# A change to a kernel

A Trainium2 kernel in raw Bass. Each change is traced through the code before it is run; then its result is given, and at the end why.

## The inputs

From the reference program:

~~~python
kernel_name = 'mk_conv_preact_d2_conv_nchw192_r2_d7508c'
~~~

The reference program's inputs, by name, type and shape:

~~~text
x: float32 [8, 96, 48, 48]
L0_conv_in_proj_w: float32 [384, 96]
L0_conv_conv_w: float32 [192, 1, 3, 3]
L0_conv_conv_b: float32 [192]
L0_conv_x_proj_w: float32 [4, 44, 192]
L0_conv_dt_w: float32 [4, 192, 12]
L0_conv_dt_b: float32 [4, 192]
L0_conv_A_logs: float32 [768, 16]
L0_conv_Ds: float32 [768]
L0_conv_ln_w: float32 [192]
L0_conv_ln_b: float32 [192]
L0_conv_out_proj_w: float32 [96, 192]
L1_conv_w_qkv: float32 [288, 96]
L1_conv_w_dw: float32 [288, 1, 3, 3]
L1_conv_w_proj: float32 [96, 96]
~~~

## The kernel

This version passes the check below. Parts that the changes do not touch are left out, as marked.

~~~python
from contextlib import ExitStack
import numpy as np
import concourse.bass as bass
from concourse import mybir
F32 = mybir.dt.float32
BF16 = mybir.dt.bfloat16
ALU = mybir.AluOpType
ACT = mybir.ActivationFunctionType
C, H, W = 96, 48, 48
L = H * W
HL = L // 2
DI, DA, DB = 192, 128, 64
K, N, R = 4, 16, 12
PC = 384
NPC = L // PC
SC = 2 * PC
NG = DI // 32
TG = 4
SPT = L // SC
# ... lines 20 to 23 left out
NT = NG * TG
YP = L // 16
HEADS, HD = 8, 12
HG = 4
# ... lines 28 to 33 stand in the diff
PADW = W + 2
# ... lines 35 to 41 stand in the diff
COPY_O, DEN_MM, DEN_LN, DEN_EXP, DIVIDE, PROJ_MM, PROJ_EV, RESIDUAL = 1, 2, 2, 3, 5, 7, 7, 8
JOBS = 3
JOB_START = (3, 10, 14)
ACT_STAGES = {"abs": 0, "relu": 0, "exp": 1, "ln": 2, "d0": 4, "u0": 5, "d1": 6, "u1": 7}
DVE_STAGES = {"add": 3, "times_u": 4, "d_rest": 5, "u_rest": 6, "d2": 7, "u2": 8}
ACT_JOBS = sorted((JOB_START[j] + t, j, i, n) for j in range(JOBS) for i, (n, t) in enumerate(ACT_STAGES.items()))
DVE_JOBS = sorted((JOB_START[j] + t, j, i, n) for j in range(JOBS) for i, (n, t) in enumerate(DVE_STAGES.items()))
# ... lines 49 to 55 stand in the diff
        order += scores[:2]
        if prev and t == DEN_MM:
            order.append(("den", 0))
        if prev and t == PROJ_MM:
            order.append(("proj", 0))
# ... lines 61 to 67 stand in the diff
    def mark(self, ins):
        ins.then_inc(self.sem, 1)
        self.n += 1
        return self.n
    def wait(self, n=None):
        self.engine.wait_ge(self.sem, self.base + (self.n if n is None else n))
    def link(self, ins):
        self.mark(ins)
        self.wait()
    def end(self):
        assert self.n == self.count, (self.n, self.count)
def build(nc, NB, a, out):
    ctx = ExitStack()
    with ctx:
        def sb(name, shape, dt=F32):
            return ctx.enter_context(nc.sbuf_tensor(name, shape, dt))
        def sem(name):
            return ctx.enter_context(nc.semaphore(name))
# ... lines 86 to 93 stand in the diff
        skip = [sb("skip_a", [128, K]), sb("skip_b", [128, K])]
        skip_sum = [sb("skip_sum_a", [128, 1]), sb("skip_sum_b", [128, 1])]
        ln_w = [sb("ln_w_a", [128, 1]), sb("ln_w_b", [128, 1])]
# ... lines 97 to 99 left out
        qkv_taps = sb("qkv_taps", [C, 27])
# ... lines 101 to 105 left out
        head_ones = sb("head_ones", [C, C])
# ... lines 107 to 111 left out
        dts = sb("dts", [128, L])
        rep = sb("rep", [128, 2 * (SPT + 1) * SC])
        st_buf = sb("st_buf", [128, 2 * L])
        rings = sb("rings", [128, 9 * PC])
        hc_buf = sb("hc_buf", [128, 2 * L])
        y_acc = sb("y_acc", [128, NT * YP])
        job_buf = sb("job_buf", [128, 10 * PC])
# ... lines 119 to 127 left out
        ut_b = u_buf[:, L + HL:2 * L]
        xin = st_buf[0:C, L:2 * L]
        bc_stage = st_buf[:, 0:L]
        pads = [hc_buf[:, 0:PADL], rings[:, 0:PAD2]]
# ... lines 132 to 139 left out
        h_ring = [rings[:, (7 + i) * PC:(8 + i) * PC] for i in range(2)]
        hc = [hc_buf[:, i * L:(i + 1) * L] for i in range(2)]
        y = [st_buf[:, 0:L], st_buf[:, L:L + HL]]
        yt = [hc_buf[:, 0:L], hc_buf[:, L:2 * L]]
        rstd = y_acc[:, 0:L]
        sq = [[rings[:, (2 * i + t) * PC:(2 * i + t + 1) * PC] for t in range(2)] for i in range(2)]
# ... lines 146 to 153 stand in the diff
        q_ring = qp_buf[:, :].rearrange("p (s h l) -> p s h l", s=NS, h=HG)
        probs = [probs_buf[:, i * PC:(i + 1) * PC] for i in range(2 * HG)]
        v_cols = v_buf[:, :].rearrange("p (m d) -> p m d", d=13)
        att_o, att_r, att_n = (att_buf[:, i * PC:(i + 1) * PC] for i in range(3))
        ps = ctx.enter_context(nc.psum_tensor("ps", [128, 8, 512], F32))
        BANK_U, BANK_Y, BANK_PV = (2, 3), 4, 7
        bc_dram = nc.dram_tensor("bc_scratch", [128, L], F32).ap()
        xn_dram = nc.dram_tensor("xn_scratch", [C, L], F32).ap()
        part_dram = nc.dram_tensor("part_scratch", [2, NG, 6, 32, L], BF16).ap()
# ... lines 163 to 172 stand in the diff
        passed = {e.engine: sem(f"passed_{n}") for n, e in (("act", nc.scalar), ("dve", nc.vector),
                                                            ("pool", nc.gpsimd), ("sp", nc.sync))}
        part_stored = [sem(f"part_stored{i}") for i in range(2)]
        st_loaded = [sem(f"st_loaded{i}") for i in range(2)]
        rep_loaded = [sem(f"rep_loaded{i}") for i in range(SPT)]
        ks_loaded = [sem(f"ks_loaded{i}") for i in range(SPT)]
        def piece(c):
            return slice(c * PC, (c + 1) * PC)
        def bank(i, p=128, n=PC):
            return ps[0:p, i, 0:n]
        def rows(c):
            hf = c // (NPC // 2)
            return slice(64 * hf, 64 * hf + 64), piece(c % (NPC // 2))
        def square(ap):
            return ap.rearrange("p (h w) -> p h w", w=W)
        def swapped(ap):
            return ap.rearrange("p (h w) -> p w h", w=W)
        def window(pad, tap, n=H):
            dy, dx = divmod(tap, 3)
# ... lines 192 to 197 stand in the diff
            slot = j * (SPT + 1) + (i - kk) % (SPT + 1)
            return rep[:, slot * SC:(slot + 1) * SC]
# ... lines 200 to 207 stand in the diff
                 (qkv_w, "qkv_wT"), (qkv_taps, "qkv_taps"), (proj_w, "proj_wT"),
                 (pick_channel, "pick_channel"), (sum_states, "sum_states"), (group_mean, "group_mean"),
                 (mean192, "mean192"), (head_ones, "head_ones"), (ident, "ident"), (pick_den, "pick_den")]
# ... lines 211 to 229 left out
        def _(sp):
            for dst, name in loads:
                sp.dma_start(dst[:, :], a[name]).then_inc(s["w_loaded"], 16)
            def load_st(kk, g):
                for q in range(2):
                    src = part_dram[kk % 2, g, 3 * q:3 * q + 3, :, :].rearrange("s d l -> (s d) l")
                    sp.dma_start(st[g % 2][q], src).then_inc(st_loaded[g % 2], 16)
            def load_rep(kk, i):
# ... lines 238 to 244 stand in the diff
                for j in range(16):
                    rows8 = y_dram[kk // 2, 8 * 2 * TG * q:8 * 2 * TG * (q + 1), j * YP:(j + 1) * YP]
                    src = y_acc[8 * j:8 * j + 8, 2 * TG * YP * q:2 * TG * YP * (q + 1)]
                    sp.dma_start(rows8.rearrange("(t d) r -> d t r", d=8),
                                 src.rearrange("p (t r) -> p t r", r=YP)).then_inc(s["y_stored"], 16)
            def store_job(b, kk, q, j):
                BI = (b * K + kk) * NS + q
                sp.wait_ge(s["job_dve"], BI * ND + place(DVE_JOBS, j, "u2"))
                for g in range(4):
                    src = jobs_p[j % 2][32 * g:32 * g + 32, :, :]
                    if j < 2:
                        group, col = g, (2 * q + j) * PC
                    else:
                        group, col = 4 + g % 2, (g // 2) * HL + q * PC
                    dst = part_dram[kk % 2, group, :, :, col:col + PC].rearrange("r d l -> d r l")
                    sp.dma_start(dst, src).then_inc(part_stored[j % 2], 16)
            def load_keys(hg, c):
                for t in range(TERMS):
                    src = qk_dram[1, t % 3, hg * HG * HD:(hg + 1) * HG * HD, c * SC:(c + 1) * SC]\
                        .rearrange("(h d) l -> d h l", d=HD)
                    sp.dma_start(k_parts[t * HD:(t + 1) * HD, :, c * SC:(c + 1) * SC], src)\
                      .then_inc(ks_loaded[c], 16)
            def load_queries(i):
                hg, n = divmod(i, NPC)
                for t in range(TERMS):
                    src = qk_dram[0, t // 3, hg * HG * HD:(hg + 1) * HG * HD, piece(n)]\
                        .rearrange("(h d) l -> d h l", d=HD)
                    sp.dma_start(q_ring[t * HD:(t + 1) * HD, i % NS, :, :], src).then_inc(s["qs_loaded"], 16)
# ... lines 273 to 275 left out
            def stretch(b, kk, q, ab):
                kidx, i = b * K + kk, kk * NS + q
                prep = kk + 1 < K and b is not None
# ... lines 279 to 310 left out
                elif prep:
                    for c in range(1, SPT):
                        sp.wait_ge(s["hc_ready"], (kidx + 1) * (2 * DSTEPS) - 2 * (SPT - c))
                        load_rep(kk + 1, c)
                    sp.wait_ge(s["ubc"], (kidx + 1) * (2 * DSTEPS))
                    sp.wait_ge(part_stored[0], (kidx + 2) * NS * 128)
# ... lines 317 to 325 stand in the diff
                sp.wait_ge(s["xd_ev"], (b + 1) * NPC)
                apart(sp)
                sp.dma_start(bc_dram, bc_stage).then_inc(s["bc_stored"], 16)
                sp.wait_ge(s["bc_stored"], 16 * (b + 1))
                apart(sp)
                for i in range(SPT):
# ... lines 332 to 341 left out
            def directions(b, ab):
                for kk in range(K):
                    kidx = b * K + kk
                    if kk + 1 == K:
                        sp.dma_start(xn, xn_dram).then_inc(s["xn_loaded"], 16)
# ... lines 347 to 360 left out
            def back(b):
                sp.wait_ge(s["y_stored"], (b + 1) * (2 * NS * 256))
                apart(sp)
                sp.dma_start(y[0], y_dram[0, 0:DA, :]).then_inc(s["y_loaded"], 16)
                sp.dma_start(yt[0], y_dram[1, 0:DA, :]).then_inc(s["y_loaded"], 16)
                for hf in range(2):
                    p = slice(64 * hf, 64 * hf + 64)
                    sp.dma_start(y[1][p, :], y_dram[0, DA:DI, hf * HL:(hf + 1) * HL]).then_inc(s["y_loaded"], 16)
                    sp.dma_start(yt[1][p, :], y_dram[1, DA:DI, :]).then_inc(s["y_loaded"], 16)
                sp.dma_start(xres[:, :], a["x"][bass.ds(b, 1), :, :].rearrange("b c l -> (b c) l"))\
                  .then_inc(s["xr_loaded"], 16)
                for t in range(2):
                    sp.wait_ge(s["a_s3"], b * 2 + t + 1)
                    for r in range(3):
# ... lines 375 to 384 stand in the diff
                        load_queries(i + 1)
                    if i + 1 == NPC:
                        for c in range(SPT):
# ... lines 388 to 390 left out
        @block.gpsimd
        def _(pool):
# ... lines 393 to 398 stand in the diff
                    def stretch(q, first):
                        for x in range(2 * BODY):
                            X = kidx * (2 * DSTEPS) + q * (2 * BODY) + x
                            tile, v = divmod(x, 2 * SPT)
                            cols = piece(natural(kk, v))
# ... lines 404 to 411 left out
            def back(b):
                pool.wait_ge(s["y_summed"], b + 1)
                apart(pool)
                pool.memset(qkv_pads[0], 0.0)
                pool.memset(qkv_pads[1], 0.0)
# ... lines 417 to 422 stand in the diff
        @block.scalar
        def _(act):
            act.wait_ge(s["w_loaded"], W_LOADED)
            act.activation(a_cols[:, :], a_cols[:, :], ACT.Exp).then_inc(s["const_set"], 1)
# ... lines 427 to 430 left out
            def group_std(b, t):
                act.wait_ge(s["gn_var"], b * 2 + t + 1)
                act.activation(gn[:, 2:3], ps[0:C, 6, 0:1], ACT.Sqrt, bias=gn_eps[0:C, :]).then_inc(s["gn_std"], 1)
            def job_stage(kidx, k, q, j, name, bk, first):
                BI = kidx * NS + q
                d, m = jobs_f[j % 2]
                bias = dt_bias[j // 2][:, k:k + 1]
# ... lines 438 to 456 left out
                elif name in ("d0", "u0"):
# ... lines 458 to 462 left out
                    r, src = (0, d) if name == "d0" else (3, m)
                    ins = act.copy(jobs_p[j % 2][:, r, :], src)
                else:
                    dve_done("d_rest" if name == "d1" else "u_rest")
                    r, src = (1, d) if name == "d1" else (4, m)
                    ins = act.copy(jobs_p[j % 2][:, r, :], src)
                ins.then_inc(s["job_act"], 1)
            def stretch(b, kk, q, first, ab, scan=True):
# ... lines 471 to 477 stand in the diff
                    if scan:
                        n = kidx * DSTEPS + q * BODY + t
# ... lines 480 to 486 left out
                    for p in range(PER_STEP * t, PER_STEP * (t + 1) if att else 0):
# ... lines 488 to 490 left out
                        act.wait_ge(s["s_done"], f * PIECES + (p + 1))
                        act.activation(probs[(m % 2) * HG + h], bank(slots["score", p]), ACT.Exp, scale=SCALE)\
                            .then_inc(s["exp_done"], 1)
# ... lines 494 to 499 left out
            def leftover(f, t, den_bank, proj_bank):
                if t == DEN_LN:
                    act.wait_ge(s["den_done"], f)
                    act.activation(att_r, bank(den_bank), ACT.Ln, scale=NEAR_1).then_inc(s["den_act"], 1)
                if t == DEN_EXP:
                    act.wait_ge(s["den_act"], f * 2 - 1)
                    act.activation(att_r, att_r, ACT.Exp, scale=-1.0).then_inc(s["den_act"], 1)
                if t == PROJ_EV:
                    act.wait_ge(s["pj_done"], f)
                    act.copy(att_r[0:C, :], bank(proj_bank, C)).then_inc(s["pj_ev"], 1)
# ... lines 510 to 512 left out
            def front(b):
                chain = Chain(act, s["act_chain"], b, ACT_CHAIN)
                group_std(b, 0)
                act.wait_ge(s["pads_zero"], b + 1)
                for c in range(NPC):
                    act.wait_ge(s["inp_mm"], b * NPC + c + 1)
                    act.copy(pad_rows(pads[0], 1 + 8 * c), square(bank(2 * (c % 2))))
                    part, _ = rows(c)
                    src = square(ps[part, 2 * (c % 2) + 1, 0:PC])
                    if c == 2:
                        act.copy(pad_rows(pads[1][64:128, :], 0, 1), src[:, 7:8, :])
# ... lines 524 to 531 stand in the diff
                    for wh in range(2):
                        dst = ut_b[64 * wh:64 * wh + 64, :].rearrange("p (w h) -> p w h", h=H)
                        src = square(u[1][64 * hh:64 * hh + 64, :])[:, :, 24 * wh:24 * wh + 24]
                        ins = act.copy(dst[:, :, 24 * hh:24 * hh + 24], src.rearrange("p h w -> p w h"))
                chain.wait()
# ... lines 537 to 544 stand in the diff
                apart(act)
                def first_jobs(q, first):
                    for when, j, _, name in ACT_JOBS:
# ... lines 548 to 554 left out
            def back(b):
                for c in range(NPC + 1):
                    if c < NPC:
# ... lines 558 to 560 left out
                        part, cols = rows(c)
                        act.activation(sq[c % 2][0], y[0][:, piece(c)], ACT.Square)
                        act.activation(sq[c % 2][1][part, :], y[1][part, cols], ACT.Square).then_inc(s["ln_sq"], 1)
# ... lines 564 to 567 left out
                for j in range(3):
                    act.wait_ge(s["ln_log"], b * NPC + 2 * j + 2)
                    x = rstd[:, 2 * j * PC:(2 * j + 2) * PC]
                    act.activation(x, x, ACT.Exp, scale=-0.5).then_inc(s["ln_rstd"], 1)
                for c in range(NPC):
# ... lines 573 to 575 left out
                    part, _ = rows(c)
                    j = 4 + 2 * (c % 2)
                    act.activation(zg[c % 2][0], bank(j), ACT.Gelu)
                    act.activation(zg[c % 2][1][part, :], ps[part, j + 1, 0:PC], ACT.Gelu).then_inc(s["z_act"], 1)
                group_std(b, 1)
                act.wait_ge(s["qkv_zero"], b + 1)
                for c in range(NPC):
                    act.wait_ge(s["qkv_mm"], b * NPC + c + 1)
# ... lines 584 to 609 stand in the diff
                last_leftover(ab)
            batches(act, front, directions, back, attention)
        @block.vector
        def _(dve):
# ... lines 614 to 619 left out
            def group_norm(b, t, chain, x):
# ... lines 621 to 628 left out
                dve.scalar_tensor_tensor(out=gn[:, 3:4], in0=gn[:, 1:2], scalar=gn[:, 1:2], in1=mv[:, 1:2],
                                         op0=ALU.mult, op1=ALU.add).then_inc(s["gn_dev"], 1)
                dve.wait_ge(s["gn_std"], b * 2 + t + 1)
                chain.link(dve.reciprocal(gn[:, 4:5], gn[:, 2:3]))
                dve.tensor_scalar(xn, x, gn[:, 0:1], gn[:, 4:5], ALU.subtract, ALU.mult)\
                   .then_inc(s["xn_ready"], 1)
# ... lines 635 to 646 stand in the diff
                            ins.then_inc(s[done], 1)
                        else:
                            marks[j] = chain.mark(ins)
                chain.wait()
            def job_stage(kidx, k, q, j, name):
# ... lines 652 to 658 left out
                if name == "add":
                    act_done("ln")
                    ins = dve.tensor_tensor(d, d, m, ALU.add)
                elif name == "times_u":
                    own("add")
                    if j == 2:
                        x = (ut_b if k % 2 else u[1])[:, bass.ds(q * PC, PC)]
                        ins = dve.tensor_tensor(m, d, x, ALU.mult)
                    elif k % 2:
                        x = swapped(u[0])[:, bass.ds(q * 16 + 8 * j, 8), :]
                        ins = dve.tensor_tensor(square(m), square(d), x, ALU.mult)
                    else:
                        ins = dve.tensor_tensor(m, d, u[0][:, bass.ds(q * (2 * PC) + j * PC, PC)], ALU.mult)
                elif name == "d_rest":
                    act_done("d0")
                    own("times_u")
                    ins = dve.tensor_tensor(d, d, P[:, 0, :], ALU.subtract)
                elif name == "u_rest":
                    act_done("u0")
                    ins = dve.tensor_tensor(m, m, P[:, 3, :], ALU.subtract)
                elif name == "d2":
                    act_done("d1")
                    ins = dve.tensor_tensor(P[:, 2, :], d, P[:, 1, :], ALU.subtract)
                else:
                    act_done("u1")
                    ins = dve.tensor_tensor(P[:, 5, :], m, P[:, 4, :], ALU.subtract)
# ... lines 685 to 695 left out
            def scan_half(kidx, kk, q, x, first):
# ... lines 697 to 707 left out
                if x % (2 * SPT):
                    prev = h_ring[(x + 1) % 2]
# ... lines 710 to 714 left out
            def y_evacuate(kidx, q, T, add):
                dve.wait_ge(s["hc_used"], kidx * NT + q * (2 * TG) + (T + 1))
                dst = y_acc[:, bass.ds(q * (2 * TG * YP) + T * YP, YP)]
# ... lines 718 to 736 left out
            def stretch(b, kk, q, first, ab, scan=True):
                kidx = b * K + kk if scan else None
                att, att_first = ab is not None, first and kk == 0
                if scan:
                    mult_b(kidx, kk, q, 0, first)
                for t in range(BODY):
# ... lines 743 to 754 left out
                    if scan and kk + 1 < K:
                        for when, j, _, name in DVE_JOBS:
                            if when == t:
                                job_stage(kidx + 1, KS_ORDER[kk + 1], q, j, name)
            def front(b):
                chain = Chain(dve, s["dve_chain"], b, DVE_CHAIN)
# ... lines 761 to 767 stand in the diff
                        job_stage(b * K, KS_ORDER[0], q, j, name)
                stretches(dve, first_jobs)
# ... lines 770 to 778 left out
            def back(b):
                chain = Chain(dve, s["dve_chain"], b, DVE_CHAIN)
# ... lines 781 to 783 left out
                for hf in range(2):
                    p = slice(64 * hf, 64 * hf + 64)
                    x = square(y[1][p, :])
                    ins = dve.tensor_tensor(x, x, swapped(yt[1][p, :])[:, 24 * hf:24 * hf + 24, :], ALU.add)
                marks.append(chain.mark(ins))
                for t in range(2):
                    chain.wait(marks[t])
                    ins = dve.scalar_tensor_tensor(out=y[t], in0=u[t], scalar=skip_sum[t][:, :], in1=y[t],
# ... lines 792 to 794 left out
                def both(c):
                    part, cols = rows(c)
                    return ((0, slice(0, 128), y[0][:, piece(c)]), (1, part, y[1][part, cols]))
                for c in range(NPC):
                    dve.wait_ge(s["ln_mean"], b * NPC + c + 1)
                    for t, p, x in both(c):
                        ins = dve.tensor_tensor(x, x, ps[p, c % 2, 0:PC], ALU.subtract)
# ... lines 802 to 804 left out
                for c in range(NPC):
                    dve.wait_ge(s["ln_rstd"], b * 3 + c // 2 + 1)
                    for t, p, x in both(c):
                        ins = dve.tensor_tensor(x, x, rstd[p, piece(c)], ALU.mult)
# ... lines 809 to 813 left out
                    for t, p, x in both(c):
                        ins = dve.tensor_tensor(x, x, zg[c % 2][t][p, :], ALU.mult)
                    ins.then_inc(s["g_ready"], 1)
                    if c:
                        dve.wait_ge(s["o_mm"], b * NPC + c)
                        x = xres[:, piece(c - 1)]
                        dve.tensor_tensor(x, x, bank((c - 1) % 2, C), ALU.add).then_inc(s["o_ev"], 1)
                dve.wait_ge(s["o_mm"], (b + 1) * NPC)
                x = xres[:, piece(NPC - 1)]
                dve.tensor_tensor(x, x, bank((NPC - 1) % 2, C), ALU.add).then_inc(s["o_ev"], 1)
# ... lines 824 to 841 stand in the diff
                for t in range(2):
                    dve.wait_ge(s["a_r1"], b * 2 + t + 1)
                    dve.wait_ge(s["a_s2"], b * 2 + t + 1)
                    dve.tensor_tensor(parts[t][2], qkv[t], parts[t][1], ALU.subtract).then_inc(s["a_s3"], 1)
# ... lines 846 to 852 stand in the diff
                for kk in range(K):
                    stretches(dve, lambda q, first: stretch(None, kk, q, first, ab, False))
# ... lines 855 to 857 left out
        def _(pe):
            pe.wait_ge(s["w_loaded"], W_LOADED)
            def group_stats(b, t):
# ... lines 861 to 866 left out
                pe.wait_ge(s["xn_ready"], b * 2 + t + 1)
# ... lines 868 to 885 left out
            def sum_tile(kidx, q, T, hh, first=False):
# ... lines 887 to 890 left out
                for i in (2 * hh, 2 * hh + 1):
                    for j in range(4):
                        col = (4 * j + i) * YP
# ... lines 894 to 897 left out
            def values(hg, f, m, wait_copied):
                pe.wait_ge(s["exp_done"], f * PIECES + (m + 1) * HG)
# ... lines 900 to 905 left out
            def denominators(f, bk):
                pe.wait_ge(s["o_copied"], f)
                pe.matmul(bank(bk), pick_den[:, :], att_o, start=True, stop=True).then_inc(s["den_done"], 1)
# ... lines 909 to 912 left out
            def job(k, j, q, bk):
# ... lines 914 to 916 left out
                else:
                    for hf in range(2):
                        col = k * 192 + 64 * (1 - hf)
                        ins = pe.matmul(bank(bk), dt_proj[1][:, col:col + 128],
                                        dts[:, bass.ds(q * PC + hf * HL, PC)], start=(hf == 0), stop=(hf == 1))
                ins.then_inc(s["dt_mm"], 1)
            def stretch(b, kk, q, first, ab, scan=True):
                kidx, hg = b * K + kk if scan else None, kk // 2
                att, att_first = ab is not None, first and kk == 0
# ... lines 926 to 943 stand in the diff
                        pe.wait_ge(s["den_act"], f * 2 - 1)
                    elif kind == "proj":
# ... lines 946 to 948 left out
                def score(p):
                    m, h = divmod(p, HG)
                    free(("score", p))
                    if h == 0 and m % (MB // SPT) == 0 and (first and kk % 2 == 0):
                        pe.wait_ge(ks_loaded[m // (MB // SPT)], (ab * 2 + hg + 1) * (16 * TERMS))
# ... lines 954 to 961 left out
                for t in range(BODY):
# ... lines 963 to 989 left out
                    if scan and t % SPT != 1:
                        T, hh = (t // SPT - 1, 0) if t % SPT else (t // SPT - 2, 1)
# ... lines 992 to 1002 left out
            def front(b):
                group_stats(b, 0)
                for c in range(NPC):
                    if c >= 2:
                        pe.wait_ge(s["inp_ev"], b * NPC + c - 1)
                    part, _ = rows(c)
                    pe.matmul(bank(2 * (c % 2)), in_proj[:, 0:DA], xn[:, piece(c)], start=True, stop=True)
                    pe.matmul(ps[part, 2 * (c % 2) + 1, 0:PC], in_proj[:, DA:DI], xn[:, piece(c)],
                              start=True, stop=True).then_inc(s["inp_mm"], 1)
                pe.wait_ge(s["u_ready"], b + 1)
                for c in range(NPC):
# ... lines 1014 to 1030 stand in the diff
                    BI = b * (K * NS) + q
                    for j in range(JOBS):
                        if j == 2:
# ... lines 1034 to 1045 left out
            def back(b):
                pe.wait_ge(s["y_summed"], b + 1)
                def over_channels(dst, w, x, c):
                    part, cols = rows(c)
                    pe.matmul(dst, w[0], x[0], start=True, stop=False)
                    return pe.matmul(dst, w[1][part, :], x[1], start=False, stop=True)
                for c in range(NPC + 1):
                    if c < NPC:
                        if c >= 2:
                            pe.wait_ge(s["ln_cent"], b * NPC + c - 1)
                        part, cols = rows(c)
                        over_channels(bank(c % 2), (mean192[:, :], mean192), (y[0][:, piece(c)], y[1][part, cols]),
                                      c).then_inc(s["ln_mean"], 1)
                    if c:
# ... lines 1060 to 1063 left out
                        part, _ = rows(c - 1)
# ... lines 1065 to 1067 left out
                pe.wait_ge(s["xn_loaded"], 16 * (b + 1))
                for c in range(NPC + 1):
                    if c < NPC:
                        if c >= 2:
                            pe.wait_ge(s["z_act"], b * NPC + c - 1)
                        part, _ = rows(c)
# ... lines 1074 to 1077 left out
                    if c:
# ... lines 1079 to 1081 left out
                        part, cols = rows(c - 1)
                        over_channels(bank((c - 1) % 2, C), (out_proj[0][:, :], out_proj[1]),
                                      (y[0][:, piece(c - 1)], y[1][part, cols]), c - 1).then_inc(s["o_mm"], 1)
                group_stats(b, 1)
                for c in range(NPC):
                    if c >= 2:
                        pe.wait_ge(s["qkv_ev"], b * NPC + c - 1)
                    for t in range(3):
# ... lines 1090 to 1115 stand in the diff
                last_leftover(ab)
            batches(pe, front, directions, back, attention)
def kernel(**inputs):
    import ml_dtypes
    import numpy as np
# ... lines 1121 to 1124 left out
    w = {n.replace("L0_conv_", "").replace("L1_conv_", "l1_"): np.asarray(v) for n, v in inputs.items()}
    def cols(m):
        return m[0:DA], np.concatenate([m[DA:DI], m[DA:DI]])
    f32 = np.float32
# ... lines 1129 to 1143 stand in the diff
    arrays["ds_a"], arrays["ds_b"] = cols(w["Ds"].reshape(K, DI).T)
    arrays["ln_w_a"], arrays["ln_w_b"] = cols(w["ln_w"].reshape(DI, 1))
    arrays["ln_b_a"], arrays["ln_b_b"] = cols(w["ln_b"].reshape(DI, 1))
    arrays["out_proj_a"], arrays["out_proj_b"] = cols(w["out_proj_w"].T)
    arrays["qkv_wT"] = w["l1_w_qkv"].T
# ... lines 1149 to 1171 left out
    arrays = {f"in_{n}": np.ascontiguousarray(v) for n, v in arrays.items()}
# ... lines 1173 to 1179 left out
~~~

## The check

Each version is built for the chip and then run in the instruction-level simulator with its race detector on. The run must end, and the outputs must be finite and agree with the reference within bounds. A version can fail by a data race, a semaphore race, a deadlock, NaN or inf, wrong values, a read of memory that it has not written, or a refusal by the build. The simulator fills memory that was never written with NaN and refuses most reads of bytes that still belong to an earlier tile.

## Change 1, to the kernel above

~~~diff
--- before.py
+++ after.py
@@ -28,6 +28,9 @@
 MB = L // 128
 TERMS = 9
 KS_ORDER = (0, 2, 1, 3)
+NORMS = 4
+DT_ROWS = {0: 0, 2: 32, 1: 64, 3: 96}
+BC_ROWS = {1: 0, 3: 32, 0: 64, 2: 96}
 SCALE = float(HD) ** -0.5
 NEAR_1 = 2.0 ** -round(np.log2(L))
 GN_EPS, LN_EPS, NORM_EPS = 1e-5, 1e-5, 1e-12
@@ -35,7 +38,7 @@
 PADL = (H + 2) * PADW
 PAD2 = (H // 2 + 2) * PADW
 LN_EXP_TABLES = "natural_log_exp_and_others"
-DVE_CHAIN, ACT_CHAIN = 89, 2
+DVE_CHAIN, ACT_CHAIN = 47, 2
 PIECES = MB * HG
 PER_STEP = PIECES // BODY
 STRETCHES = K * NS
@@ -49,7 +52,7 @@
 NA, ND = len(ACT_JOBS), len(DVE_JOBS)
 def place(jobs, j, name):
     return 1 + next(i for i, x in enumerate(jobs) if x[1] == j and x[3] == name)
-def ring_slots(att, prev, prep):
+def ring_slots(att, prev, prep, scan=True):
     order = []
     for t in range(BODY):
         scores = [("score", PER_STEP * t + i) for i in range(PER_STEP)] if att else []
@@ -61,7 +64,8 @@
         if prep and t in JOB_START:
             order.append(("job", JOB_START.index(t)))
         order += scores[2:]
-    return {x: 5 + i % 2 for i, x in enumerate(order)}, order
+    first, n = (5, 2) if scan else (0, 7)
+    return {x: first + i % n for i, x in enumerate(order)}, order, n
 class Chain:
     def __init__(self, engine, sem, b, count):
         self.engine, self.sem, self.base, self.count, self.n = engine, sem, b * count, count, 0
@@ -86,8 +90,7 @@
         in_proj = sb("in_proj", [C, 2 * DI])
         taps = [sb("taps_a", [128, 9]), sb("taps_b", [128, 9])]
         conv_bias = [sb("conv_bias_a", [128, 1]), sb("conv_bias_b", [128, 1])]
-        xdt = [sb("xdt_a", [128, K * 32]), sb("xdt_b", [128, K * 32])]
-        xbc = [sb("xbc_a", [128, K * 32]), sb("xbc_b", [128, K * 32])]
+        x_proj = [sb("x_proj_a", [128, 2 * 128]), sb("x_proj_b", [128, 2 * 128])]
         dt_proj = [sb("dt_proj_a", [128, K * DA]), sb("dt_proj_b", [128, K * 192])]
         dt_bias = [sb("dt_bias_a", [128, K]), sb("dt_bias_b", [128, K])]
         a_cols = sb("a_cols", [128, K * NG * TG])
@@ -146,8 +149,8 @@
         zg = [[rep[:, (2 * i + t) * PC:(2 * i + t + 1) * PC] for t in range(2)] for i in range(2)]
         qkv_pads = [u_buf[0:C, 0:PADL], hc_buf[0:C, 0:PADL], st_buf[0:C, 0:PADL]]
         qkv = [dts[0:C, :], rep[0:C, 0:L], rep[0:C, L:2 * L]]
-        nsq = [rings[0:C, i * PC:(i + 1) * PC] for i in range(2)]
-        nrt = [rings[0:C, (2 + i) * PC:(3 + i) * PC] for i in range(2)]
+        nsq = [rings[0:C, i * HL:(i + 1) * HL] for i in range(2)]
+        nrt = [y_acc[0:C, i * HL:(i + 1) * HL] for i in range(2)]
         half = [hc_buf[:, :].bitcast(BF16), st_buf[:, :].bitcast(BF16)]
         parts = [[half[q][0:C, r * L:(r + 1) * L] for r in range(3)] for q in range(2)]
         k_parts = kp_buf[:, :].rearrange("p (h l) -> p h l", h=HG)
@@ -163,10 +166,10 @@
         y_dram = nc.dram_tensor("y_scratch", [2, DI, L], F32).ap()
         qk_dram = nc.dram_tensor("qk_scratch", [2, 3, C, L], BF16).ap()
         names = """w_loaded const_set eps_set skip_summed x_loaded xr_loaded gn_stat gn_mean gn_dev gn_var
-            gn_std xn_ready xn_stored xn_loaded inp_mm inp_ev pads_zero conv_done u_ready xd_mm xd_ev bc_stored
+            gn_std xn_ready xn_stored xn_loaded inp_mm inp_ev pads_zero tap_mult tap_added conv_done u_ready xd_mm xd_ev bc_stored
             dt_mm job_act job_dve dbc ubc da_ready b_ready h_ready hc_ready hc_used y_ev y_stored y_loaded
             y_summed ln_mean ln_cent ln_sq ln_var ln_log ln_rstd z_mm z_act g_ready o_mm o_ev
-            qkv_mm qkv_ev qkv_zero qkv_conv n_sq n_ss n_rt n_mul a_s1 a_r1 a_s2 a_s3 a_stored
+            qkv_mm qkv_ev qkv_zero qkv_conv n_sq n_ss n_max n_ln n_rt n_mul a_s1 a_r1 a_s2 a_s3 a_stored
             v_tr v_ev v_ones pv_zero qs_loaded s_done exp_done pv_done o_copied den_done den_act on_ready
             pj_done pj_ev xo_done out_stored dve_chain act_chain""".split()
         s = {n: sem(n) for n in names}
@@ -192,6 +195,33 @@
             return pad.rearrange("p (h w) -> p h w", w=PADW)[:, dy:dy + n, dx:dx + W]
         def pad_rows(pad, r, n=PC // W):
             return pad.rearrange("p (h w) -> p h w", w=PADW)[:, r:r + n, 1:1 + W]
+        def front_units():
+            tmp = [rep[:, i * HL:(i + 1) * HL] for i in range(3)]
+            work = [(window(pads[1], tap, H // 2), taps[1][:, tap:tap + 1], square(u[1])) for tap in range(9)]
+            return work, [square(x) for x in tmp], 1, 0, 0
+        def back_units():
+            tmp = [job_buf[0:C, i * HL:(i + 1) * HL] for i in range(3)]
+            work = [(window(qkv_pads[2], tap)[:, hf * (H // 2):(hf + 1) * (H // 2), :],
+                     qkv_taps[:, 18 + tap:19 + tap], square(qkv[2][:, hf * HL:(hf + 1) * HL]))
+                    for tap in range(9) for hf in range(2)]
+            return work, [square(x) for x in tmp], 2, 9, 8
+        def unit_products(act, b, units):
+            work, tmp, direct, p0, s0 = units
+            for n, (src, w, dst) in enumerate(work):
+                i = n - direct
+                if i >= 3:
+                    act.wait_ge(s["tap_added"], b * 24 + s0 + i - 2)
+                act.activation(dst if i < 0 else tmp[i % 3], src, ACT.Copy, scale=w).then_inc(s["tap_mult"], 1)
+        def unit_sums(pool, b, units):
+            work, tmp, direct, p0, s0 = units
+            for n, (_, _, dst) in enumerate(work):
+                i = n - direct
+                if i < 0:
+                    continue
+                pool.wait_ge(s["tap_mult"], b * 27 + p0 + n + 1)
+                if i >= direct:
+                    pool.wait_ge(s["tap_added"], b * 24 + s0 + i - direct + 1)
+                pool.tensor_tensor(dst, dst, tmp[i % 3], ALU.add).then_inc(s["tap_added"], 1)
         def natural(kk, v):
             return 2 * SPT - 1 - v if KS_ORDER[kk] >= 2 else v
         def rep_third(j, kk, i):
@@ -200,8 +230,8 @@
         def rep_piece(j, kk, v):
             return rep_third(j, kk, v // 2)[:, piece(natural(kk, v) % 2)]
         loads = [(in_proj, "in_projT"), (taps[0], "taps_a"), (taps[1], "taps_b"),
-                 (conv_bias[0], "conv_b_a"), (conv_bias[1], "conv_b_b"), (xdt[0], "xdt_a"), (xdt[1], "xdt_b"),
-                 (xbc[0], "xbc_a"), (xbc[1], "xbc_b"), (dt_proj[0], "dt_proj_a"), (dt_proj[1], "dt_proj_b"),
+                 (conv_bias[0], "conv_b_a"), (conv_bias[1], "conv_b_b"), (x_proj[0], "x_proj_a"),
+                 (x_proj[1], "x_proj_b"), (dt_proj[0], "dt_proj_a"), (dt_proj[1], "dt_proj_b"),
                  (dt_bias[0], "dt_b_a"), (dt_bias[1], "dt_b_b"), (a_cols, "a_logs"), (skip[0], "ds_a"),
                  (skip[1], "ds_b"), (ln_w[0], "ln_w_a"), (ln_w[1], "ln_w_b"), (ln_b[0], "ln_b_a"),
                  (ln_b[1], "ln_b_b"), (out_proj[0], "out_proj_a"), (out_proj[1], "out_proj_b"),
@@ -238,7 +268,8 @@
                 k = KS_ORDER[kk]
                 cc = SPT - 1 - i if k >= 2 else i
                 for j in range(2):
-                    row = bc_dram[32 * k + N * j:32 * k + N * (j + 1), cc * SC:(cc + 1) * SC]
+                    r = BC_ROWS[k] + N * j
+                    row = bc_dram[r:r + N, cc * SC:(cc + 1) * SC]
                     sp.dma_start(rep_third(j, kk, i), bass.AP(row.tensor, row.offset, [[0, 8], [L, N], [1, SC]]))\
                       .then_inc(rep_loaded[i], 16)
             def store_y(kk, q):
@@ -317,9 +348,15 @@
                     load_st(kk + 1, 1)
                 if turn:
                     next_keys(ab, i, 2)
+            def first_queries_keys():
+                load_queries(0)
+                for c in range(SPT):
+                    load_keys(0, c)
             def front(b):
                 sp.dma_start(xin, a["x"][bass.ds(b, 1), :, :].rearrange("b c l -> (b c) l"))\
                   .then_inc(s["x_loaded"], 16)
+                if not (isinstance(b, int) and b == 0):
+                    first_queries_keys()
                 sp.wait_ge(s["xn_ready"], b * 2 + 1)
                 apart(sp)
                 sp.dma_start(xn_dram, xn).then_inc(s["xn_stored"], 16)
@@ -375,10 +412,8 @@
                         sp.dma_start(qk_dram[t, r], parts[t][r]).then_inc(s["a_stored"], 16)
                 sp.wait_ge(s["a_stored"], (b + 1) * 96)
                 apart(sp)
-                load_queries(0)
-                for c in range(SPT):
-                    load_keys(0, c)
             def attention(ab):
+                first_queries_keys()
                 for i in range(STRETCHES):
                     if i + 1 < STRETCHES:
                         sp.wait_ge(s["s_done"], (ab * STRETCHES + i) * PIECES + 1)
@@ -393,6 +428,7 @@
             def front(b):
                 pool.memset(pads[0], 0.0)
                 pool.memset(pads[1], 0.0).then_inc(s["pads_zero"], 1)
+                unit_sums(pool, b, front_units())
             def directions(b, ab):
                 for kk in range(K):
                     kidx = b * K + kk
@@ -417,6 +453,7 @@
                 pool.wait_ge(s["o_mm"], (b + 1) * NPC)
                 apart(pool)
                 pool.memset(qkv_pads[2], 0.0).then_inc(s["qkv_zero"], 1)
+                unit_sums(pool, b, back_units())
                 pool.wait_ge(s["a_stored"], (b + 1) * 96)
                 apart(pool)
             batches(pool, front, directions, back, lambda ab: None)
@@ -471,7 +508,7 @@
                 kidx, k = b * K + kk if scan else None, KS_ORDER[kk]
                 att, att_first = ab is not None, first and kk == 0
                 prep = scan and kk + 1 < K
-                slots, _ = ring_slots(att, att and not att_first, prep)
+                slots, _, _ = ring_slots(att, att and not att_first, prep, scan)
                 if att:
                     f = ab * STRETCHES + kk * NS + q
                 for t in range(BODY):
@@ -524,8 +561,11 @@
                     if c == 3:
                         act.copy(pad_rows(pads[1][0:64, :], H // 2 + 1, 1), src[:, 0:1, :])
                     act.copy(pad_rows(pads[1][part, :], 1 + 8 * (c % 3)), src).then_inc(s["inp_ev"], 1)
+                act.wait_ge(s["inp_ev"], (b + 1) * NPC)
+                unit_products(act, b, front_units())
+                act.wait_ge(s["tap_added"], b * 24 + 8)
+                chain.mark(act.activation(u[1], u[1], ACT.Gelu, bias=conv_bias[1][:, :]))
                 act.wait_ge(s["conv_done"], b + 1)
-                chain.mark(act.activation(u[1], u[1], ACT.Gelu, bias=conv_bias[1][:, :]))
                 chain.mark(act.activation(u[0], u[0], ACT.Gelu, bias=conv_bias[0][:, :]))
                 chain.wait(1)
                 for hh in range(2):
@@ -537,8 +577,9 @@
                 ins.then_inc(s["u_ready"], 1)
                 for c in range(NPC):
                     act.wait_ge(s["xd_mm"], b * NPC + c + 1)
-                    act.copy(dts[:, piece(c)], bank(2 * (c % 2)))
-                    act.copy(bc_stage[:, piece(c)], bank(2 * (c % 2) + 1)).then_inc(s["xd_ev"], 1)
+                    for dst, odd, p in ((dts, 0, 0), (bc_stage, 0, 64), (bc_stage, 1, 0), (dts, 1, 64)):
+                        ins = act.copy(dst[p:p + 64, piece(c)], ps[p:p + 64, 2 * (c % 2) + odd, 0:PC])
+                    ins.then_inc(s["xd_ev"], 1)
                 chain.end()
                 act.preload_act_table_set(LN_EXP_TABLES)
                 act.wait_ge(s["xn_stored"], 16 * (b + 1))
@@ -584,26 +625,29 @@
                     for t in range(3):
                         ins = act.copy(pad_rows(qkv_pads[t], 1 + 8 * c), square(bank(3 * (c % 2) + t, C)))
                     ins.then_inc(s["qkv_ev"], 1)
+                act.wait_ge(s["qkv_ev"], (b + 1) * NPC)
+                unit_products(act, b, back_units())
                 act.wait_ge(s["qkv_conv"], b + 1)
-                n_all = 2 * NPC
-                for n in range(n_all + 1):
-                    if n < n_all:
+                act.preload_act_table_set(LN_EXP_TABLES)
+                for n in range(NORMS + 1):
+                    if n < NORMS:
                         if n >= 2:
-                            act.wait_ge(s["n_ss"], b * n_all + n - 1)
-                        act.activation(nsq[n % 2], qkv[n // NPC][:, piece(n % NPC)], ACT.Square)\
+                            act.wait_ge(s["n_ss"], b * NORMS + n - 1)
+                        act.activation(nsq[n % 2], qkv[n // 2][:, (n % 2) * HL:(n % 2 + 1) * HL], ACT.Square)\
                             .then_inc(s["n_sq"], 1)
                     if n:
-                        act.wait_ge(s["n_ss"], b * n_all + n)
-                        if n >= 3:
-                            act.wait_ge(s["n_mul"], b * n_all + n - 2)
-                        act.activation(nrt[(n - 1) % 2], bank((n - 1) % 2, C), ACT.Sqrt).then_inc(s["n_rt"], 1)
+                        x = nrt[(n - 1) % 2]
+                        act.wait_ge(s["n_max"], b * NORMS + n)
+                        act.activation(x, x, ACT.Ln).then_inc(s["n_ln"], 1)
+                        act.wait_ge(s["n_ln"], b * NORMS + n)
+                        act.activation(x, x, ACT.Exp, scale=-0.5).then_inc(s["n_rt"], 1)
+                act.wait_ge(s["tap_added"], (b + 1) * 24)
                 for t in range(2):
-                    act.wait_ge(s["n_mul"], b * n_all + (t + 1) * NPC)
+                    act.wait_ge(s["n_mul"], b * NORMS + 2 * (t + 1))
                     act.copy(parts[t][0], qkv[t]).then_inc(s["a_s1"], 1)
                 for t in range(2):
                     act.wait_ge(s["a_r1"], b * 2 + t + 1)
                     act.copy(parts[t][1], qkv[t]).then_inc(s["a_s2"], 1)
-                act.preload_act_table_set(LN_EXP_TABLES)
             def attention(ab):
                 for kk in range(K):
                     stretches(act, lambda q, first: stretch(None, kk, q, first, ab, False))
@@ -635,12 +679,12 @@
             def conv(chain, work, done):
                 marks = {}
                 for tap in range(9):
-                    for j, (dst, pad, w, n) in enumerate(work):
+                    for j, (dst, pad, w) in enumerate(work):
                         if tap == 0:
-                            ins = dve.tensor_scalar(square(dst), window(pad, 0, n), w[:, 0:1], None, ALU.mult)
+                            ins = dve.tensor_scalar(square(dst), window(pad, 0), w[:, 0:1], None, ALU.mult)
                         else:
                             chain.wait(marks[j])
-                            ins = dve.scalar_tensor_tensor(out=square(dst), in0=window(pad, tap, n),
+                            ins = dve.scalar_tensor_tensor(out=square(dst), in0=window(pad, tap),
                                                            scalar=w[:, tap:tap + 1], in1=square(dst),
                                                            op0=ALU.mult, op1=ALU.add)
                         if tap == 8 and j == len(work) - 1:
@@ -761,7 +805,7 @@
                 dve.wait_ge(s["x_loaded"], 16 * (b + 1))
                 group_norm(b, 0, chain, xin)
                 dve.wait_ge(s["inp_ev"], (b + 1) * NPC)
-                conv(chain, [(u[1], pads[1], taps[1], H // 2), (u[0], pads[0], taps[0], H)], "conv_done")
+                conv(chain, [(u[0], pads[0], taps[0])], "conv_done")
                 fronts[0] = chain.n
                 def first_jobs(q, first):
                     for when, j, _, name in DVE_JOBS:
@@ -824,18 +868,22 @@
                 dve.wait_ge(s["o_ev"], (b + 1) * NPC)
                 group_norm(b, 1, chain, xres[:, :])
                 dve.wait_ge(s["qkv_ev"], (b + 1) * NPC)
-                conv(chain, [(qkv[t], qkv_pads[t], qkv_taps[:, 9 * t:9 * t + 9], H) for t in range(3)], "qkv_conv")
+                conv(chain, [(qkv[t], qkv_pads[t], qkv_taps[:, 9 * t:9 * t + 9]) for t in range(2)], "qkv_conv")
                 dve.memset(bank(BANK_PV), 0.0).then_inc(s["pv_zero"], 1)
                 dve.memset(v_cols[:, :, HD:HD + 1], 1.0).then_inc(s["v_ones"], 1)
-                n_all = 2 * NPC
-                for n in range(n_all):
-                    dve.wait_ge(s["n_rt"], b * n_all + n + 1)
-                    r = nrt[n % 2]
-                    chain.link(dve.tensor_scalar(r, r, NORM_EPS, None, ALU.max))
-                    chain.link(dve.reciprocal(r, r))
-                    x = qkv[n // NPC][:, piece(n % NPC)]
-                    dve.tensor_tensor(x, x, r, ALU.mult).then_inc(s["n_mul"], 1)
-                dve.wait_ge(s["n_mul"], (b + 1) * n_all)
+                for n in range(NORMS + 1):
+                    if n < NORMS:
+                        dve.wait_ge(s["n_ss"], b * NORMS + n + 1)
+                        if n >= 2:
+                            dve.wait_ge(s["n_mul"], b * NORMS + n - 1)
+                        dve.tensor_scalar(nrt[n % 2].rearrange("p (a r) -> p a r", a=3),
+                                          ps[0:C, 3 * (n % 2):3 * (n % 2) + 3, 0:PC], NORM_EPS ** 2, None, ALU.max)\
+                           .then_inc(s["n_max"], 1)
+                    if n:
+                        dve.wait_ge(s["n_rt"], b * NORMS + n)
+                        x = qkv[(n - 1) // 2][:, ((n - 1) % 2) * HL:((n - 1) % 2 + 1) * HL]
+                        dve.tensor_tensor(x, x, nrt[(n - 1) % 2], ALU.mult).then_inc(s["n_mul"], 1)
+                dve.wait_ge(s["n_mul"], (b + 1) * NORMS)
                 for t in range(2):
                     dve.wait_ge(s["a_s1"], b * 2 + t + 1)
                     dve.tensor_tensor(qkv[t], qkv[t], parts[t][0], ALU.subtract).then_inc(s["a_r1"], 1)
@@ -846,7 +894,7 @@
                 for j in range(5):
                     m0, m1 = 4 * j, min(4 * j + 4, MB)
                     dve.wait_ge(s["v_tr"], b * 5 + j + 1)
-                    src = ps[:, 2 + j % 2, 0:(m1 - m0) * C].rearrange("p (m d) -> p m d", d=HD)
+                    src = ps[:, 6 - j % 2, 0:(m1 - m0) * C].rearrange("p (m d) -> p m d", d=HD)
                     dve.tensor_copy(v_cols[:, m0 * HEADS:m1 * HEADS, 0:HD], src).then_inc(s["v_ev"], 1)
                 chain.end()
             def attention(ab):
@@ -926,18 +974,21 @@
                 prev = att and not att_first
                 prev_hg = (kk * NS - 1) // NPC if first else hg
                 prep = scan and kk + 1 < K
-                slots, order = ring_slots(att, prev, prep)
+                slots, order, n_banks = ring_slots(att, prev, prep, scan)
                 f = ab * STRETCHES + kk * NS + q if att else None
                 BI = (kidx + 1) * NS + q if prep else None
                 def free(item):
                     i = order.index(item)
-                    if i < 2:
+                    if i < n_banks:
                         if prev:
-                            pe.wait_ge(s["exp_done"], f * PIECES)
+                            last = PIECES if scan else 1 + max(
+                                x - y for y in (0, 2) for x in range(PIECES - n_banks + y, PIECES + y)
+                                if x % n_banks == i)
+                            pe.wait_ge(s["exp_done"], (f - 1) * PIECES + last)
                         elif not first and prep:
                             pe.wait_ge(s["job_act"], BI * NA)
                         return
-                    kind, n = order[i - 2]
+                    kind, n = order[i - n_banks]
                     if kind == "score":
                         pe.wait_ge(s["exp_done"], f * PIECES + (n + 1))
                     elif kind == "den":
@@ -1014,17 +1065,14 @@
                     if c >= 2:
                         pe.wait_ge(s["xd_ev"], b * NPC + c - 1)
                     part, cols = rows(c)
-                    for w, bk in ((xdt, 2 * (c % 2)), (xbc, 2 * (c % 2) + 1)):
+                    for odd in range(2):
                         for t in range(2):
-                            for k in range(K):
-                                if t:
-                                    lhs, x = w[1][part, 32 * k:32 * k + 32], (ut_b if k % 2 else u[1])[part, cols]
-                                    x = square(x)
-                                else:
-                                    lhs = w[0][:, 32 * k:32 * k + 32]
-                                    x = (swapped if k % 2 else square)(u[0])[:, 8 * c:8 * c + 8, :]
-                                ins = pe.matmul(square(ps[32 * k:32 * k + 32, bk, 0:PC]), lhs, x,
-                                                start=(t == 0), stop=(t == 1))
+                            w = x_proj[t][:, odd * 128:(odd + 1) * 128]
+                            if t:
+                                w, x = w[part, :], square((ut_b if odd else u[1])[part, cols])
+                            else:
+                                x = (swapped if odd else square)(u[0])[:, 8 * c:8 * c + 8, :]
+                            ins = pe.matmul(square(bank(2 * (c % 2) + odd)), w, x, start=(t == 0), stop=(t == 1))
                     ins.then_inc(s["xd_mm"], 1)
                 pe.wait_ge(s["xd_ev"], (b + 1) * NPC)
                 def first_jobs(q, first):
@@ -1090,26 +1138,27 @@
                         ins = pe.matmul(bank(3 * (c % 2) + t, C), qkv_w[:, t * C:(t + 1) * C], xn[:, piece(c)],
                                         start=True, stop=True)
                     ins.then_inc(s["qkv_mm"], 1)
-                pe.wait_ge(s["qkv_conv"], b + 1)
-                n_all = 2 * NPC
-                for n in range(n_all):
-                    pe.wait_ge(s["n_sq"], b * n_all + n + 1)
+                for n in range(NORMS):
+                    pe.wait_ge(s["n_sq"], b * NORMS + n + 1)
                     if n >= 2:
-                        pe.wait_ge(s["n_rt"], b * n_all + n - 1)
-                    pe.matmul(bank(n % 2, C), head_ones[:, :], nsq[n % 2], start=True, stop=True)\
-                      .then_inc(s["n_ss"], 1)
+                        pe.wait_ge(s["n_max"], b * NORMS + n - 1)
+                    for i in range(3):
+                        ins = pe.matmul(bank(3 * (n % 2) + i, C), head_ones[:, :], nsq[n % 2][:, piece(i)],
+                                        start=True, stop=True)
+                    ins.then_inc(s["n_ss"], 1)
+                pe.wait_ge(s["n_max"], (b + 1) * NORMS)
+                pe.wait_ge(s["tap_added"], (b + 1) * 24)
                 for j in range(5):
                     if j >= 2:
                         pe.wait_ge(s["v_ev"], b * 5 + j - 1)
                     for m in range(4 * j, min(4 * j + 4, MB)):
                         col = (m % 4) * C
-                        ins = pe.transpose(ps[:, 2 + j % 2, col:col + C], qkv[2][:, m * 128:(m + 1) * 128],
+                        ins = pe.transpose(ps[:, 6 - j % 2, col:col + C], qkv[2][:, m * 128:(m + 1) * 128],
                                            ident[:, :])
                     ins.then_inc(s["v_tr"], 1)
                 pe.wait_ge(s["v_ev"], (b + 1) * 5)
                 pe.wait_ge(s["v_ones"], b + 1)
                 pe.wait_ge(s["pv_zero"], b + 1)
-                pe.wait_ge(s["n_rt"], (b + 1) * n_all)
             def attention(ab):
                 for kk in range(K):
                     stretches(pe, lambda q, first: stretch(None, kk, q, first, ab, False))
@@ -1129,15 +1178,15 @@
     arrays = {"x": x.reshape(NB, C, L), "in_projT": w["in_proj_w"].T}
     arrays["taps_a"], arrays["taps_b"] = cols(w["conv_w"].reshape(DI, 9))
     arrays["conv_b_a"], arrays["conv_b_b"] = cols(w["conv_b"].reshape(DI, 1))
-    xdt, xbc = np.zeros((DI, K, 32), f32), np.zeros((DI, K, 32), f32)
+    x_proj = np.zeros((DI, 2, 128), f32)
     dt_a, dt_b = np.zeros((128, K, DA), f32), np.zeros((128, K, 192), f32)
     for k in range(K):
-        xdt[:, k, 0:R] = w["x_proj_w"][k, 0:R].T
-        xbc[:, k, :] = w["x_proj_w"][k, R:R + 2 * N].T
-        dt_a[32 * k:32 * k + R, k, :] = w["dt_w"][k, 0:DA].T
-        dt_b[32 * k:32 * k + R, k, 64:128] = w["dt_w"][k, DA:DI].T
-    arrays["xdt_a"], arrays["xdt_b"] = cols(xdt.reshape(DI, K * 32))
-    arrays["xbc_a"], arrays["xbc_b"] = cols(xbc.reshape(DI, K * 32))
+        r, r_bc = DT_ROWS[k], BC_ROWS[k]
+        x_proj[:, k % 2, r:r + R] = w["x_proj_w"][k, 0:R].T
+        x_proj[:, k % 2, r_bc:r_bc + 2 * N] = w["x_proj_w"][k, R:R + 2 * N].T
+        dt_a[r:r + R, k, :] = w["dt_w"][k, 0:DA].T
+        dt_b[r:r + R, k, 64:128] = w["dt_w"][k, DA:DI].T
+    arrays["x_proj_a"], arrays["x_proj_b"] = cols(x_proj.reshape(DI, 2 * 128))
     arrays["dt_proj_a"], arrays["dt_proj_b"] = dt_a.reshape(128, K * DA), dt_b.reshape(128, K * 192)
     arrays["dt_b_a"], arrays["dt_b_b"] = cols(w["dt_b"].T)
     arrays["a_logs"] = w["A_logs"].reshape(K * NG * TG, 128).T
~~~

### Trace

1. Hunks in order.
   - New constants: `NORMS`, `DT_ROWS`, `BC_ROWS`. `DVE_CHAIN` goes 89 to 47.
   - `ring_slots` takes `scan` and gives banks 0 to 6 when there is no scan.
   - `xdt`/`xbc` become `x_proj`. `nsq` becomes two HL pieces of `rings`, and `nrt` moves to `y_acc`.
   - Four semaphores: `tap_mult`, `tap_added`, `n_max`, `n_ln`.
   - Unit helpers put the `u[1]` and `qkv[2]` convolutions on ScalarE products and Pool sums.
   - `load_rep` uses `BC_ROWS`. The first query/key loads move from SP `back` to `front` and `attention`.
   - ACT front and back, DVE conv and norms, PE `free`, x-projection, norms and transposes, and the host arrays all change.

2. Front units. There are 9 taps and `direct` is 1. Product 0 goes to `u[1]`, and products 1 to 8 (i = 0..7) go to `tmp[i % 3]`. At i = 3 the product waits `tap_added` >= 1, so add 0 has read tmp 0. At i = 7 it waits 5, so add 4 has read tmp 1. Pool add i = 0 waits `tap_mult` >= 2, which covers product 0 too. Add i = 1 waits `tap_added` >= 1, and add 7 waits 7. The front totals are 9 products and 8 adds.

3. Back units. There are 18 units and `direct` is 2. Add i = 0 waits 27b+9+3. Add i = 2 waits 24b+8+1, so add 0, the earlier add on the same half, is complete. Add 15 waits 24b+22, which means add 13 is complete. Adds number 16 and the per-batch total is 24. Products total 27. Both strides agree with the code.
   - The Pool cores each touch their own partitions, and the read-after-write pairs have semaphore waits.

4. Are the temporaries free? Front tmp is `rep[:, 0:3456]` of 6144 columns. It overlaps the old `qkv[1]` and `qkv[2]`. ACT first waits `inp_mm`, which PE issues after `v_ev`, so the transposes' reads of `qkv[2]` are over. `pads_zero` comes from Pool after its `a_stored` wait, so DVE's last `qkv[1]` read is over. `load_rep` comes after `xd_ev`, behind every add. Back tmp is `job_buf[0:C, 0:3456]` of 3840. The products start after all of `qkv_ev`, so even if the unseen `xn` lines place it there, its last matmul reads are done.

5. Sources. `pads[1]` is in `rings`, and ACT waits all `inp_ev` before reading it. `qkv_pads[2]` is in `st_buf`. `parts[1][0]` overwrites it only after `act.wait_ge(s["tap_added"], (b + 1) * 24)`, which implies every product ended. The window has 24 rows of 48 at `hf * 24`, and the destination is 1152 columns, so the shapes match. The `[P, 1]` scale is a pointer operand that ACTIVATE accepts.

6. The gelu of `u[1]` moves ahead of the `conv_done` wait. It waits `tap_added` 24b+8, exactly the front's last add. It is still mark 1 and `u[0]` mark 2, so `chain.wait(1)` guards the `ut_b` copies and `ACT_CHAIN` stays 2.

7. DVE chain count. Front conv drops from 17 marks to 8, back conv from 26 to 17, and the norm links from 24 to 0. 89 - 9 - 9 - 24 = 47, which is the constant, so `chain.end()` holds.

8. X-projection. The even bank holds dt0 at 0, dt2 at 32, bc0 at 64 and bc2 at 96. The odd bank holds bc1 at 0, bc3 at 32, dt1 at 64 and dt3 at 96. The copies send even 0:64 and odd 64:128 to `dts`, and even 64:128 and odd 0:64 to `bc_stage`. Each keeps its own partitions. `load_rep` reads `BC_ROWS[k] + N * j`, and `dt_a`/`dt_b` use `DT_ROWS`.
   - Unused output rows are zero because the weights are zero, so no NaN enters the dt matmul.
   - Both matmuls of a bank are consecutive, with start on t = 0. `xd_mm` is on the last one, and `xd_ev` is on the last of four copies.
   - SBUF size is equal: 4*128 against 2*256 words per partition.

9. Norm pipeline, by hand.
   - ACT square 0 gives `n_sq` 1, PE fills banks 0-2 (`n_ss` 1), DVE max gives `n_max` 1, and ACT does Ln, a wait on `n_ln`, then Exp (`n_rt` 1).
   - DVE does max 1 and then multiply 0 (`n_mul` 1).
   - PE n = 2 waits `n_sq` 3 and `n_max` 1. ACT square 2 waits `n_ss` 1. DVE max 2 waits `n_ss` 3 and `n_mul` 1, which depends on `n_rt` 1 only.
   - At the end, ACT n = 4 waits `n_max` 4, issued by DVE at n = 3 before its own `n_rt` 3 wait is finished with. `n_rt` 3 comes in ACT trip 3. No cycle appears.

10. Norm values: exp(-0.5 ln(max(ss, eps^2))) equals 1/max(sqrt(ss), eps). 1e-24 is a normal fp32 number. The DVE source spans three banks, 96x3x384, and the rearranged output matches. `nsq` ends at 2304 of 3456 in `rings`, and `nrt` ends likewise in `y_acc`, whose `rstd` reads are earlier DVE work already followed by `g_ready`, `o_mm` and `qkv_mm`.

11. PE lost its `qkv_conv` wait. Its first norm matmul waits `n_sq`, which ACT issues after all `qkv_ev`, so banks 0-5 are drained. The transposes now use 6 and 5. Bank 5 is released by `n_max` (b+1)*4, bank 6 was last used by `group_stats`, and `qkv[2]` is complete through `tap_added`. The dropped final `n_rt` wait protected PSUM that ACT no longer reads; `n_max` replaces it.

12. Bank ring without a scan. The printed counts give NS = 3, BODY = 24 and 72 scores. A stretch has 72 or 74 items. For slot 0, index 70 is score 70 without leftovers and score 68 with them, so `last` is 71, covering both. Slot 3 takes index 66 (score 66) or 73 (score 71), so `last` is 72. These waits depend on scores already issued. Within a stretch, item 7 waits for item 0, and the den item at index 8 waits for score 1. The scan case reduces to `last` = 72, giving the old f*72. ACT calls `ring_slots` with the same arguments. PV bank 7 is outside the ring.

13. Query/key loads. `back` ends with `a_stored` waited, so `qk_dram` is filled before `front(b)` of the next batch or `attention` reads it. Each batch gets one load set, so the cumulative counts remain. The `batches` body is left out, but the `ab` arguments fit this pairing.

14. Semaphores number 82 named plus a few dozen, below the 256 on the core, of which some are reserved. The table preload precedes Ln, and that set serves the later Exp.

15. Nothing found fails. The riskiest new access is ACT writing front temporaries over old `qkv` data in `rep`, closed by `act.wait_ge(s["inp_mm"], ...)` behind PE's `v_ev` wait together with `pads_zero` behind `a_stored`. What remains is the unseen aliases and `batches`. The forecast is a pass.

Verdict before the run: it passes the check (chance of passing: 87 in 100).

### Result

The version passed the check.

## Why change 1 passed

A near version failed with a data race:

~~~text
PsumBankConflict: PSUM bank conflict (core 0): PE WRITE(ps) and the earlier Activation READ(ps) both use PSUM bank 5, partitions 0-31, and nothing orders them: the earlier instruction is Activation instruction #964 and engine PE is only synchronized with Activation instructions through #963.
Prior Instruction I-8608 : ACT Activation wait:S[s_done]>=R[Activation_tmp_8605] out=[dt.float32@probs_buf_set+2688:[[3072, 128], [1, 384]]] in=[dt.float32@ps_set+2560:[[4096, 128], [1, 384]], 0, 0.28867513459481287, 0] func=ActivationFunctionType.Exp  update:S[exp_done]++1
[cut]
~~~

From that version to this one:

~~~diff
--- before.py
+++ after.py
@@ -982,6 +982,7 @@
                     if i < n_banks:
                         if prev:
-                            last = max(x - y for y in (0, 2) for x in range(PIECES - n_banks + y, PIECES + y)
-                                       if x % n_banks == i) + 1
+                            last = PIECES if scan else 1 + max(
+                                x - y for y in (0, 2) for x in range(PIECES - n_banks + y, PIECES + y)
+                                if x % n_banks == i)
                             pe.wait_ge(s["exp_done"], (f - 1) * PIECES + last)
                         elif not first and prep:
~~~

The easiest break is PE's first writes of a stretch into the score ring, when the previous stretch's exps may still read those banks. The short count `x % n_banks == i` assumes that 0 or 2 extra items (`den`, `proj`) shifted the previous stretch's late scores. That suits stretches without a scan. With a scan and `prep`, `ring_slots` also appends three jobs, so the shift is 3 or 5 and, with two banks, the parity flips.

By hand: 72 scores plus 5 extras end at index 76, so score 71 sits in slot 0, bank 5. The near version's formula gives slot 0 score 70, hence `last` 71, and PE may write bank 5 before the final exp has read it.

The message fits: the Activation reads `ps_set+2560`, which is bank 5 (5 × 512), and writes `probs_buf_set+2688`, which is `probs[7]`, the place of score 71. PE is synchronized only one instruction short of it. That the PE write is the next stretch's first score is likely; the message does not print it.

`last = PIECES if scan` waits for (f - 1) * 72 + 72, the old `f * PIECES`, so every exp is done. The deciding rule, that two engines may not touch one PSUM bank and quadrant unordered, comes from the message and agrees with the Trainium skill's PSUM page.

On a chip. No chip run of this version is shown, and a pass in the simulator leaves that open.

The trace in hindsight. The forecast was right. Step 12 decided it: it computed `last` for seven banks and noted that the scan case keeps "the old f*72". It did not show why scan stretches need that, namely the three job items. One loose count: step 14's "plus a few dozen" semaphores, where the printed code adds 14 (4 `passed`, 2 `part_stored`, 2 `st_loaded`, 3 `rep_loaded`, 3 `ks_loaded`) to the 82. The other numbers recount correctly, 47 chain marks included. NS = 3 and BODY = 24 are inferred, since their lines are left out. Step 13 rested on the unseen `batches`, and step 4 partly on unseen `xn` lines; the pass settles both for the simulator.

To carry over. When a wait is cut from "all reads done" to a per-slot count, recompute which item last held each slot for every mix of extra items in the previous round, here scores with `den`, `proj` and the three jobs.
